# A change to a kernel

A Trainium2 kernel in raw Bass. Each change is traced through the code before it is run; then its result is given, and at the end why.

## The inputs

From the reference program:

~~~python
kernel_name = 'mk_gnn_resnorm_d1_gnn_r32_6c48cc'
~~~

The reference program's inputs, by name, type and shape:

~~~text
x: float32 [3125, 128]
src: int32 [100000]
dst: int32 [100000]
L0_gnn_Wq: float32 [2, 128, 128]
L0_gnn_bq: float32 [2, 128]
L0_gnn_Wk: float32 [2, 128, 128]
L0_gnn_bk: float32 [2, 128]
L0_gnn_Wv: float32 [2, 128, 128]
L0_gnn_bv: float32 [2, 128]
L0_gnn_Wo: float32 [2, 128, 128]
L0_gnn_bo: float32 [2, 128]
L0_gnn_Wpos: float32 [2, 128, 128]
L0_gnn_bpos: float32 [2, 128]
L0_gnn_Wdeg: float32 [2, 1, 128]
L0_gnn_bdeg: float32 [2, 128]
L0_gnn_ln1_g: float32 [2, 128]
L0_gnn_ln1_b: float32 [2, 128]
L0_gnn_ln2_g: float32 [2, 128]
L0_gnn_ln2_b: float32 [2, 128]
L0_gnn_W1: float32 [2, 128, 512]
L0_gnn_b1: float32 [2, 512]
L0_gnn_W2: float32 [2, 512, 128]
L0_gnn_b2: float32 [2, 128]
~~~

## The kernel

This version passes the check below. Parts that the changes do not touch are left out, as marked.

~~~python
import math
import numpy as np
import concourse.bass as bass
from concourse import mybir
from contextlib import ExitStack
F32 = mybir.dt.float32
BF16 = mybir.dt.bfloat16
I32 = mybir.dt.int32
ALU = mybir.AluOpType
ACT = mybir.ActivationFunctionType
AX = mybir.AxisListType
N, E, D, H, L, FF = 3125, 100000, 128, 8, 2, 512
HD = D // H
P = 128
NT = -(-N // P)
NLAST = N - (NT - 1) * P
GC = 8
GE = GC * P
NG = -(-E // GE)
ELAST = E - (NG - 1) * GE
LAST_CHUNKS = -(-ELAST // P)
MW = D + H
SLOTS = 4
ROWS = 3
TURN = 2 * ROWS
UN = 5
TURN_OF_DVE = 12
NU = NT // UN
FC = FF // P
LO = 64
HI = -(-N // (2 * LO)) * 2
EC = NG * GC
ER = E // P
EREST = E - P * ER
HB = 28
NHB = EC // HB
HOTS = 3
ROWS_AT = 3
FOLD_AT = 5
STATS_AT = 3
SCALES_AT = 5
QKV_AT = 9
TAB_PIECES = (0, 6, 12, 18, 22, NT)
FIRST_SLOT, SLOT_END = 24, 48
NSLOT = SLOT_END - FIRST_SLOT
TAIL = 3
PAD = 16
EPS = 1e-5
CLIP = 50.0
SCALE = float(HD) ** 0.5
MEAN_DEG = (E + N) / N
TOFF = 32
FAR = 1 << 20
MAXPAIRS = NG * NT
WORD_BITS = 12
WORD = 1 << WORD_BITS
assert MAXPAIRS + TOFF < WORD and MAXPAIRS * WORD < 1 << 24
assert 2 * SLOT_END + 2 == NG and 2 * FIRST_SLOT % TURN_OF_DVE == 0 and 2 * SLOT_END % TURN_OF_DVE == 0 and 2 * PAD >= NSLOT and NT % UN == 0 and NHB * HB == EC and HB % 2 == 0 and ER < EC and NG % SLOTS == 2
def gnn_program(nc, x_d, src_d, dst_d, W, out_d):
    ctx = ExitStack()
    with ctx:
        def sb(name, shape, dt=F32):
            return ctx.enter_context(nc.sbuf_tensor(name, shape, dt))
        def sem(name):
            return ctx.enter_context(nc.semaphore(name))
        def spread(ap, axis, n):
            new = ap.unsqueeze(axis)
            shape = list(new.shape)
            shape[axis] = n
            return new.broadcast_to(shape)
        def sems(name, n=L):
            return [sem(f"{name}{i}") for i in range(n)]
        x = sb("x", [P, NT, D])
        qkv = sb("qkv", [P, NT, 3 * D])
        q_parts = sb("q_parts", [P, NT, 3 * D], BF16)
        acc = sb("acc", [P, NT, MW])
        x1 = sb("x1", [P, NT, D])
        kv = sb("kv", [P, SLOTS, GC, 2 * D])
        dst_rows = sb("dst_rows", [P, ROWS, GE], I32)
        dst_col = sb("dst_col", [P, GC, NG])
        src_idx = sb("src_idx", [P, GC, NG], I32)
        pair_tab = sb("pair_tab", [1, NG + 2], I32)
        dist = sb("dist", [P, GE], BF16)
        hotT = sb("hotT", [P, 2, GE], BF16)
        hot = sb("hot", [P, 2, GC, P])
        prod = sb("prod", [P, GE])
        dots = sb("dots", [P, GC * H])
        not_nan = sb("not_nan", [P, GC * H])
# ... lines 89 to 138 left out
        def row_buf(k, dt=F32):
            return kv_flat[0:NG, k * GE:(k + 1) * GE].bitcast(dt) if dt != F32 else kv_flat[0:NG, k * GE:(k + 1) * GE]
        src_i, dst_i, src_f, dst_f, dst_back = row_buf(0, I32), row_buf(1, I32), row_buf(2), row_buf(6), row_buf(7)
        ext = sb("ext", [NG, 2])
# ... lines 143 to 150 left out
        def carve(at, *shape):
            names = " ".join(f"d{k}" for k in range(len(shape)))
            sizes = {f"d{k}": n for k, n in enumerate(shape)}
            return qf[:, at:at + math.prod(shape)].rearrange(f"p ({names}) -> p {names}", **sizes)
# ... lines 155 to 171 left out
        ps = ctx.enter_context(nc.psum_tensor("ps", [P, 8, 512], F32))
# ... lines 173 to 179 left out
        def bank(b, n):
            return ps[:, b, 0:n]
        in_slot = {"agT": bank(5, P), "o": bank(5, P), "z1T": bank(5, P), "h": [ps[:, 6, c * P:(c + 1) * P] for c in range(FC)],
                   "y": bank(6, P), "z2T": bank(4, P), "qkv": bank(4, 3 * D)}
        in_tail = [{"agT": bank(2 * f, P), "o": bank(2 * f + 1, P), "z1T": bank(2 * f, P),
# ... lines 185 to 187 left out
        kv_tab = [nc.dram_tensor(f"kv_tab{l}", [NT * P, 2 * D], F32) for l in range(L)]
# ... lines 189 to 256 left out
        agg_done = sems("agg_done")
        evac_done = sems("evac_done")
        rs_done = sems("rs_done")
        ag_done = sems("ag_done")
        agT_ps = sems("agT_ps")
        agT_done = sems("agT_done")
# ... lines 263 to 288 left out
        NCONST = 12
        RAW_LOADS = 16
        KEPT_LOADS = 4
        def pair_words(eng, base):
            read = {}
            def word(d):
                if d not in read:
                    w = eng.value_load(pair_tab[0:1, bass.ds(base + d + 2, 1)], min_val=0, max_val=MAXPAIRS * WORD + WORD - 1)
                    least = 0 if isinstance(base, int) and base + d < 0 else 1
                    read[d] = (eng.snap((w >> WORD_BITS).with_bounds(min_val=least, max_val=MAXPAIRS)),
                               eng.snap((w & (WORD - 1)).with_bounds(min_val=1, max_val=MAXPAIRS + TOFF)))
                return read[d]
            return word
        def tile_of(eng, pr, shift):
            return eng.snap((pr + TOFF - shift).with_bounds(min_val=0, max_val=NT - 1))
        def after(eng, semaphore, n):
            if not isinstance(n, int) or n > 0:
                eng.wait_ge(semaphore, n)
        def not_before(slot, n):
            return not isinstance(slot, int) or slot >= n
        def opens(slot):
            return not isinstance(slot, int) or slot < NSLOT
        def slot_tile(eng, j):
            t = eng.value_load(slot_tab[0:1, bass.ds(j, 1)], min_val=0, max_val=NT - 2)
            return eng.snap(t.with_bounds(min_val=0, max_val=NT - 2))
        def tail_start(eng):
            t = eng.value_load(slot_tab[0:1, NSLOT:NSLOT + 1], min_val=0, max_val=NT - TAIL)
            return eng.snap(t.with_bounds(min_val=0, max_val=NT - TAIL))
        def settle(eng):
            eng.wait_ge(consts, NCONST)
        def wait_for_number(eng, semaphore, n):
            eng.wait_ge(semaphore, n)
            eng.sem_inc(numbers_read, 1)
        def slots_less_tiles(eng):
            return eng.value_load(slot_tab[0:1, NSLOT + 1:NSLOT + 2], min_val=NSLOT - NT + TAIL, max_val=NSLOT)
        def early_number(eng, t):
            return eng.snap(t + slots_less_tiles(eng))
        def tail_number(eng):
            return eng.snap(slots_less_tiles(eng) + (NT - TAIL))
        def at(t):
            return bass.ds(t, 1)
        @block.sync
        def _(sp):
# ... lines 332 to 342 left out
                def load(to, what, done=raw_in):
                    sp.dma_start(to, what).then_inc(done[l], 16)
                load(wpos, W["Wpos"][l])
                for n, k in enumerate(("Wq", "Wk", "Wv")):
                    load(wqkv[:, n * D:(n + 1) * D], W[k][l])
                for n, k in enumerate(("ln1_g", "ln1_b", "ln2_g", "ln2_b", "bpos", "bdeg")):
                    load(vecs[:, l, n:n + 1], W[k][l:l + 1, :].rearrange("a p -> p a"))
                load(vecs[:, l, 6:7], W["Wdeg"][l].rearrange("a p -> p a"))
                for n, k in enumerate(("bq", "bk", "bv")):
                    load(bqkv_row[:, n * D:(n + 1) * D], W[k][l:l + 1, :])
                load(w1, W["W1"][l])
                load(b1_row, W["b1"][l:l + 1, :])
            for l in range(L):
                load(wo[:, l, :], W["Wo"][l], kept_in)
                load(w2[:, l, :, :], W["W2"][l].rearrange("(c p) n -> p c n", p=P), kept_in)
                load(bo_row[:, l, :], W["bo"][l:l + 1, :], kept_in)
                load(b2_row[:, l, :], W["b2"][l:l + 1, :], kept_in)
            table = kv_tab[0][:, :].rearrange("(t p) d -> p t d", p=P)
            for a, b in zip(TAB_PIECES, TAB_PIECES[1:]):
                sp.wait_ge(kv_done, b)
                sp.dma_start(table[:, a:b, :], qkv[:, a:b, D:3 * D]).then_inc(tab_out, 16)
            sp.wait_ge(tab_ready, 1)
            for l in range(L):
                def store(t, s, rows=P):
                    if l < L - 1:
                        to = kv_tab[l + 1][t * P:(t + 1) * P, :] if isinstance(t, int) else kv_tab[l + 1][bass.ds(t * P, P), :]
                        sp.dma_start(to, qkv[:, at(t), D:3 * D].rearrange("p o d -> p (o d)")).then_inc(row_out[l], 16)
                    else:
                        to = out_d[t * P:t * P + rows, :] if isinstance(t, int) else out_d[bass.ds(t * P, P), :]
                        sp.dma_start(to, z2[s][0:rows, :]).then_inc(row_out[l], 16)
                def stored(n):
                    if not isinstance(n, int) or n > 0:
                        wait_for_number(sp, row_out[l], 16 * n)
                def ready(n):
                    wait_for_number(sp, next_done if l < L - 1 else z2_done[l], n)
                for g in range(NG):
                    r = g % ROWS
                    if g >= ROWS:
                        sp.wait_ge(exp_done[l], max(1, g - ROWS))
                    elif l:
                        sp.wait_ge(exp_done[l - 1], NG)
                    rows = min(GE, E - g * GE)
                    sp.dma_start(dst_rows[:, r, 0:rows], dst_d[g * GE:g * GE + rows].partition_broadcast(P)).then_inc(rows_in[l][r], 16)
                    k = (g - 8) // 2
                    if g % 2 == 0 and FIRST_SLOT <= k < SLOT_END:
                        n = k - FIRST_SLOT
                        ready(n + 1)
                        stored(n)
                        store(slot_tile(sp, n), 0)
                for n in range(NSLOT - 3, NSLOT):
                    ready(n + 1)
                    stored(n)
                    store(slot_tile(sp, n), 0)
                start = tail_start(sp)
                with sp.If(start < NT - TAIL):
                    with sp.Fori(start, NT - TAIL) as t:
                        n = early_number(sp, t)
                        ready(n + 1)
                        stored(n)
                        store(t, 0)
                n = tail_number(sp)
                stored(n)
                for f in range(TAIL):
                    t = NT - TAIL + f
                    ready(n + f + 1)
                    store(t, f, N - t * P if t == NT - 1 else P)
                if l == L - 1:
                    stored(n + TAIL)
        @block.gpsimd
        def _(pool):
            pool.iota(lo_ref, pattern=[[2, LO // 2], [1, 2]], base=0, channel_multiplier=0,
                      allow_small_or_imprecise_dtypes=True).then_inc(refs_done, 1)
            pool.memset(x[:, NT - 1, :], 0.0).then_inc(x_clear, 1)
            pool.memset(ident[:, :], 0.0).then_inc(consts, 1)
            pool.wait_ge(consts, 1)
            pool.affine_select(out=ident[:, :], in_=ident[:, :], compare_op=ALU.not_equal, fill=1.0, base=0,
                               pattern=[[-1, P]], channel_multiplier=1).then_inc(consts, 1)
            pool.memset(ones[:, :], 1.0).then_inc(consts, 1)
            pool.memset(shared[:, :], 1.0 / P).then_inc(consts, 1)
            pool.memset(is_node[:, :], 1.0).then_inc(consts, 1)
            pool.memset(zeros[:, :], 0.0).then_inc(consts, 1)
            pool.wait_ge(consts, 6)
            nc.gpsimd.tensor_tensor(centre[:, :], ident[:, :], shared[:, :], ALU.subtract).then_inc(consts, 1)
            pool.affine_select(out=is_node[:, :], in_=is_node[:, :], compare_op=ALU.is_ge, fill=0.0, base=N - 1,
                               pattern=[[-P, NT]], channel_multiplier=-1).then_inc(consts, 1)
            pool.affine_select(out=below[:, :], in_=ones[0:NG, 0:NG], compare_op=ALU.is_ge, fill=0.0, base=-1,
                               pattern=[[1, NG]], channel_multiplier=-1).then_inc(consts, 1)
# ... lines 430 to 438 left out
            for l in range(L):
                if l == 0:
                    pool.wait_ge(tab_out, 16 * NU)
                    pool.wait_ge(cols_read, 2)
                else:
                    pool.wait_ge(tab_ready, 1)
                    wait_for_number(pool, row_out[l - 1], 16 * (tail_number(pool) + TAIL))
                for g in range(NG):
# ... lines 447 to 449 left out
                    elif l == 0 and g == SLOTS - 1:
                        pool.wait_ge(npair_ready, 1)
                    for c in range(LAST_CHUNKS if g == NG - 1 else GC):
                        pool.indirect_dma_start(kv[:, u, c, :], None, kv_tab[l][:, :],
                                                bass.IndirectOffsetOnAxis(ap=src_idx[:, c, at(g)], axis=0)).then_inc(kv_in[l][u], 16)
        @block.scalar
        def _(act):
            links = [0]
            def link(ins):
                links[0] += 1
                ins.then_inc(act_chain, 1)
                act.wait_ge(act_chain, links[0])
            def stats_sd():
                act.wait_ge(mv_done, 3)
                nc.scalar.activation(sd[:, :], var[:, :], ACT.Sqrt, bias=eps_col[:, :]).then_inc(sd_done, 1)
            def normalise(t):
                after(act, tp_done, t - UN + 1)
                nc.scalar.activation(z[:, t % UN, :], x[:, t, :], ACT.Identity,
                                     bias=nmr[:, at(t)], scale=rstd[:, at(t)]).then_inc(z_done, 1)
# ... lines 469 to 508 left out
            for l in range(L):
                def copy_agT(n, s, banks):
                    act.wait_ge(agT_ps[l], n + 1)
                    nc.scalar.activation(agT[s], banks["agT"], ACT.Copy).then_inc(agT_done[l], 1)
                def inverse_root(n, s, which, moments, log, scale):
                    act.wait_ge(moments, n + 1)
                    nc.scalar.activation(spot[:, s, which, 8:9], spot[:, s, which, 7:8], ACT.Ln, bias=eps_col[:, :]).then_inc(log, 1)
                    act.wait_ge(log, n + 1)
                    nc.scalar.activation(spot[:, s, which, 9:10], spot[:, s, which, 8:9], ACT.Exp, scale=-0.5).then_inc(scale, 1)
                def scale_x2(n, s):
                    inverse_root(n, s, 0, x2_moments[l], x2_log[l], x2_scale[l])
                def scale_x3(n, s):
                    inverse_root(n, s, 1, x3_moments[l], x3_log[l], x3_scale[l])
                def copy_z1T(n, s, banks):
                    act.wait_ge(z1T_ps[l], n + 1)
                    nc.scalar.activation(z1T[s], banks["z1T"], ACT.Copy).then_inc(z1T_done[l], 1)
                def gelu(n, s, banks):
                    act.wait_ge(h_ps[l], n + 1)
                    for c in range(FC):
                        last = nc.scalar.activation(hid[s][:, c * P:(c + 1) * P], banks["h"][c], ACT.Gelu, bias=b1f[:, l, c:c + 1])
                    last.then_inc(h_done[l], 1)
                def copy_z2T(n, s, banks):
                    if l < L - 1:
                        act.wait_ge(z2T_ps, n + 1)
                        nc.scalar.activation(z2T[s], banks["z2T"], ACT.Identity, bias=1.0).then_inc(z2T_done, 1)
                def log_and_exp():
                    nc.scalar.preload_act_table_set("natural_log_exp_and_others")
                log_and_exp()
                if l:
                    act.wait_ge(layer_done, l)
                with act.Fori(0, NU) as i:
                    tb = bass.ds(UN * i, UN)
                    if l == 0:
                        act.wait_ge(qkv_done, UN * i + UN)
                    nc.scalar.activation(q_parts[:, tb, 0:D], qkv[:, tb, 0:D], ACT.Copy).then_inc(q_part[0], 1)
                with act.Fori(0, NU) as i:
                    tb = bass.ds(UN * i, UN)
                    act.wait_ge(q_rest, l * NU + i + 1)
                    nc.scalar.activation(q_parts[:, tb, D:2 * D], acc[:, tb, 0:D], ACT.Copy).then_inc(q_part[1], 1)
                act.sem_inc(hotT_used[l], 2)
                act.sem_inc(hotT_ready[l], 1)
                if l == 0:
                    act.wait_ge(tab_ready, 1)
                def one_hots(word, d, r, n):
                    a = word(d - 1)[0]
                    b, shift = word(d)
                    act.wait_ge(rows_in[l][r], 16 * (n + 1))
                    with act.Fori(a, b) as pr:
                        t = tile_of(act, pr, shift)
                        act.wait_ge(hotT_ready[l], pr + 1)
                        nc.scalar.activation(dist[:, :], dst_rows[:, r, :], ACT.Abs, bias=neg_node[:, at(t)]).then_inc(dist_done[l], 1)
                        act.wait_ge(dist_done[l], pr + 1)
                        act.wait_ge(hotT_used[l], pr + 1)
                        nc.scalar.activation(hotT[:, bass.ds(pr % 2, 1), :], dist[:, :], ACT.Relu, bias=1.0, scale=-1.0).then_inc(hotT_ready[l], 1)
                def weights(u, g):
                    act.wait_ge(att_done[l], g + 1)
                    nc.scalar.activation(msg[:, u % 2, :, D:MW], att[:, :].rearrange("p (c h) -> p c h", h=H), ACT.Exp,
                                         scale=1.0 / SCALE)
                    nc.scalar.activation(shares, att[:, :].rearrange("p (c h) -> p c h", h=H), ACT.Exp,
                                         scale=1.0 / SCALE).then_inc(exp_done[l], 1)
                word = pair_words(act, 0)
                one_hots(word, 0, 0, 0)
                act.wait_ge(self_att, l + 1)
                nc.scalar.activation(acc[:, :, D:MW], self_scores.rearrange("p (t h) -> p t h", h=H), ACT.Exp,
                                     scale=1.0 / SCALE).then_inc(self_exp, 1)
                one_hots(word, 1, 1, 0)
                def edge_group(word, d, g, u, r, n, slot=None):
                    even, odd = (slot is not None and u % 2 == k for k in (0, 1))
                    if even and not_before(slot, 1):
                        copy_z1T(slot - 1, 0, in_slot)
                    if even and not_before(slot, 2):
                        copy_z2T(slot - 2, 0, in_slot)
                    weights(u, g)
                    if odd and not_before(slot, 1):
                        scale_x3(slot - 1, 0)
                    if odd and opens(slot):
                        scale_x2(slot, 0)
                    if even and opens(slot):
                        copy_agT(slot, 0, in_slot)
                    if even and not_before(slot, 1):
                        gelu(slot - 1, 0, in_slot)
                        log_and_exp()
                    if not isinstance(g, int) or g + 2 < NG:
                        one_hots(word, d + 2, r, n)
                with act.Fori(0, 2 * FIRST_SLOT // TURN) as i:
                    word = pair_words(act, TURN * i)
                    for u in range(TURN):
                        edge_group(word, u, TURN * i + u, u, (u + 2) % ROWS, TURN // ROWS * i + (u + 2) // ROWS)
                word = pair_words(act, 0)
                for g in range(2 * FIRST_SLOT, 2 * FIRST_SLOT + TURN):
                    edge_group(word, g, g, g, (g + 2) % ROWS, (g + 2) // ROWS, slot=g // 2 - FIRST_SLOT)
                with act.Fori(2 * FIRST_SLOT // TURN + 1, 2 * SLOT_END // TURN) as i:
                    word = pair_words(act, TURN * i)
                    number = act.snap((TURN // 2 * i - FIRST_SLOT).with_bounds(min_val=TURN // 2, max_val=NSLOT - TURN // 2))
                    for u in range(TURN):
                        edge_group(word, u, TURN * i + u, u, (u + 2) % ROWS, TURN // ROWS * i + (u + 2) // ROWS, slot=number + u // 2)
                for g in range(NG - 2, NG):
                    edge_group(None, g, g, g, 0, 0, slot=NSLOT)
                copy_z2T(NSLOT - 1, 0, in_slot)
                start = tail_start(act)
                with act.If(start < NT - TAIL):
                    with act.Fori(start, NT - TAIL) as t:
                        n = early_number(act, t)
                        copy_agT(n, 0, in_slot)
                        scale_x2(n, 0)
                        copy_z1T(n, 0, in_slot)
                        gelu(n, 0, in_slot)
                        log_and_exp()
                        scale_x3(n, 0)
                        copy_z2T(n, 0, in_slot)
                n = tail_number(act)
                for f in range(TAIL):
                    copy_agT(n + f, f, in_tail[f])
                for f in range(TAIL):
                    scale_x2(n + f, f)
                for f in range(TAIL):
                    copy_z1T(n + f, f, in_tail[f])
                for f in range(TAIL):
                    gelu(n + f, f, in_tail[f])
                log_and_exp()
                for f in range(TAIL):
                    scale_x3(n + f, f)
                for f in range(TAIL):
                    copy_z2T(n + f, f, in_tail[f])
        @block.vector
        def _(dve):
            links = [0]
            def link(ins):
                links[0] += 1
                ins.then_inc(chain, 1)
                dve.wait_ge(chain, links[0])
            def tile_stats(t):
                nc.vector.bn_stats(stats[:, at(t), :], x[:, at(t), :]).then_inc(st_done, 1)
            def variance():
                dve.wait_ge(st_done, NT)
                nc.vector.tensor_tensor(half_gap[:, :], stats[:, :, 1], stats[:, :, 4], ALU.subtract)
                nc.vector.tensor_tensor(mean2[:, :], stats[:, :, 1], stats[:, :, 4], ALU.add)
                nc.vector.tensor_tensor(sq_dev[:, :], stats[:, :, 2], stats[:, :, 5], ALU.add).then_inc(mv_done, 1)
                dve.wait_ge(mv_done, 1)
                nc.vector.scalar_tensor_tensor(out=gap2[:, :], in0=half_gap[:, :], scalar=0.25, in1=half_gap[:, :],
                                               op0=ALU.mult, op1=ALU.mult).then_inc(mv_done, 1)
                dve.wait_ge(mv_done, 2)
                nc.vector.scalar_tensor_tensor(out=var[:, :], in0=sq_dev[:, :], scalar=1.0 / D, in1=gap2[:, :],
                                               op0=ALU.mult, op1=ALU.add).then_inc(mv_done, 1)
            def scales():
                dve.wait_ge(sd_done, 1)
                nc.vector.reciprocal(rstd[:, :], sd[:, :]).then_inc(rstd_done, 1)
                dve.wait_ge(rstd_done, 1)
                link(nc.vector.scalar_tensor_tensor(out=nmr[:, :], in0=mean2[:, :], scalar=-0.5, in1=rstd[:, :],
                                                    op0=ALU.mult, op1=ALU.mult))
                nc.vector.tensor_scalar(nmr[:, :], nmr[:, :], 1.0, None, ALU.add).then_inc(nmr_done, 1)
            nc.vector.memset(src_ci[:, ER:EC], -1).then_inc(pad_clear, 1)
            nc.vector.memset(src_i[NG - 2:NG, :], -1).then_inc(rows_clear, 1)
# ... lines 662 to 671 left out
            def hot_block(k):
                dve.wait_ge(hot_used, k + 1)
                for hots, parts, n in ((hot_lo, src_lo, LO), (hot_hi, src_hi, HI)):
                    last = nc.vector.tensor_tensor(hots[k % HOTS].rearrange("p c (n two) -> p c n two", two=2),
                                                   spread(lo_ref[:, 0:n // 2, :], 1, HB),
                                                   spread(parts[:, k * HB:(k + 1) * HB, :], 2, n // 2), ALU.is_equal)
                last.then_inc(hot_ready, 1)
# ... lines 679 to 690 left out
            def slot_words_out():
                low = ps[0:1, 7, 384:384 + NG]
                a, b = 2 * FIRST_SLOT, 2 * SLOT_END
                numbers = lane_row[0:1, FIRST_SLOT:SLOT_END]
                for buf in slot_f:
                    link(nc.vector.memset(buf[:, 0:PAD], 1.0 - FIRST_SLOT))
                least = slot_f[0][:, PAD:PAD + NSLOT]
                link(nc.vector.tensor_copy(least, low[:, a - 1:b - 1:2]))
# ... lines 699 to 707 left out
                last = slot_row[:, NSLOT:NSLOT + 1]
                link(nc.vector.tensor_scalar(last, last, float(NT - TAIL), None, ALU.min))
                for g in range(2 * SLOT_END - 1, NG):
                    link(nc.vector.tensor_tensor(last, last, low[:, g:g + 1], ALU.min))
                link(nc.vector.tensor_scalar(slot_row[:, NSLOT + 1:NSLOT + 2], last, -1.0, float(NSLOT), ALU.mult, ALU.add))
# ... lines 713 to 746 left out
            dve.wait_ge(deg_sd, 1)
            link(nc.vector.tensor_scalar(dcol[:, 2:3], dcol[:, 1:2], 1e-6, None, ALU.add))
            link(nc.vector.reciprocal(dcol[:, 3:4], dcol[:, 2:3]))
            link(nc.vector.tensor_scalar(degn[:, :], dev[:, :], dcol[:, 3:4], None, ALU.mult))
            for t in range(NT):
                dve.wait_ge(qkv_ps, t + 1)
# ... lines 753 to 763 left out
            for l in range(L):
                def blocks():
                    return dve.Fori(0, NU)
                def rest(tb):
                    return acc[:, tb, 0:D]
# ... lines 769 to 797 left out
                link(nc.vector.tensor_copy(lanes, lane_row[:, :]))
                dve.sem_inc(evac_done[l], 2)
                def evacuate(end, shift):
                    t = tile_of(dve, end - 1, shift)
                    dve.wait_ge(agg_done[l], end)
                    dve.wait_ge(evac_done[l], end + 1)
                    nc.vector.tensor_tensor(acc[:, at(t), :], acc[:, at(t), :],
                                            agg.unsqueeze(1), ALU.add).then_inc(evac_done[l], 1)
                def one_hot(u, g, t):
                    nc.vector.scalar_tensor_tensor(out=hot[:, u % 2, :, :], in0=dst_col[:, :, at(g)].broadcast_to([P, GC, P]),
                                                   scalar=neg_base[:, at(t)], in1=spread(lanes, 1, GC),
                                                   op0=ALU.add, op1=ALU.is_equal).then_inc(hot_done[l], 1)
                def further_tiles(u, g, a, b, shift):
                    with dve.If(b > a + 1):
                        with dve.Fori(a + 1, b) as pr:
                            dve.wait_ge(agg_done[l], pr)
                            one_hot(u, g, tile_of(dve, pr, shift))
                            evacuate(pr, shift)
                x_in_l = x if l == 0 else x1
                def share_out(t, n, s):
                    nc.vector.reciprocal(rsum[:, s, :], acc[:, at(t), D:MW].rearrange("p o h -> p (o h)")).then_inc(rs_done[l], 1)
                    dve.wait_ge(rs_done[l], n + 1)
                    nc.vector.tensor_tensor(ag[s].rearrange("p (h d) -> p h d", d=HD),
                                            acc[:, at(t), 0:D].rearrange("p o (h d) -> p (o h) d", d=HD),
                                            spread(rsum[:, s, :], 2, HD), ALU.mult).then_inc(ag_done[l], 1)
                def moments(n, s, which, source, summed, stats_done, moments_done):
                    settle(dve)
                    dve.wait_ge(summed, n + 1)
                    nc.vector.bn_stats(spot[:, s, which, 0:6], source).then_inc(stats_done, 1)
                    settle(dve)
                    dve.wait_ge(stats_done, n + 1)
                    nc.vector.bn_aggr(spot[:, s, which, 6:8], spot[:, s, which, 0:6]).then_inc(moments_done, 1)
                def add_attention(t, n, s, banks):
                    dve.wait_ge(o_ps[l], n + 1)
                    nc.vector.tensor_tensor(x2[s].unsqueeze(1), x_in_l[:, at(t), :], banks["o"].unsqueeze(1), ALU.add).then_inc(x2_sum[l], 1)
                    moments(n, s, 0, x2[s], x2_sum[l], x2_stats[l], x2_moments[l])
                def normalise_x2(n, s):
                    dve.wait_ge(x2_scale[l], n + 1)
                    nc.vector.tensor_scalar(z1[s], x2[s], spot[:, s, 0, 6:7], spot[:, s, 0, 9:10],
                                            ALU.subtract, ALU.mult).then_inc(z1_done[l], 1)
                def add_ffn(t, n, s, banks):
                    dve.wait_ge(y_ps[l], n + 1)
                    if l < L - 1:
                        nc.vector.tensor_tensor(x1[:, at(t), :], x2[s].unsqueeze(1), banks["y"].unsqueeze(1), ALU.add).then_inc(x3_sum[l], 1)
                        moments(n, s, 1, x1[:, at(t), :].rearrange("p o d -> p (o d)"), x3_sum[l], x3_stats[l], x3_moments[l])
                    else:
                        nc.vector.tensor_tensor(x3[s], x2[s], banks["y"], ALU.add).then_inc(x3_sum[l], 1)
                        dve.wait_ge(x3_sum[l], n + 1)
                        nc.vector.tensor_tensor(x3[s].unsqueeze(1), x3[s].unsqueeze(1), x[:, at(t), :], ALU.add).then_inc(x3_first, 1)
                        moments(n, s, 1, x3[s], x3_first, x3_stats[l], x3_moments[l])
                def normalise_x3(t, n, s, before=None):
                    dve.wait_ge(x3_scale[l], n + 1)
                    if l < L - 1:
                        source = x1[:, at(t), :]
                    else:
                        source = x3[s].unsqueeze(1)
                        before = n if before is None else before
                        if not isinstance(before, int) or before > 0:
                            dve.wait_ge(row_out[l], 16 * before)
                    nc.vector.tensor_scalar(z2[s].unsqueeze(1), source, spot[:, s, 1, 6:7], spot[:, s, 1, 9:10],
                                            ALU.subtract, ALU.mult).then_inc(z2_done[l], 1)
                def next_row(t, n, s, banks, before=None):
                    if l < L - 1:
                        dve.wait_ge(next_ps, n + 1)
                        before = n if before is None else before
                        if not isinstance(before, int) or before > 0:
                            dve.wait_ge(row_out[l], 16 * before)
                        nc.vector.scalar_tensor_tensor(out=qkv[:, at(t), :], in0=degw[:, l + 1, :].unsqueeze(1), scalar=degn[:, at(t)],
                                                       in1=banks["qkv"].unsqueeze(1), op0=ALU.mult, op1=ALU.add).then_inc(next_done, 1)
                def edge_group(u, i, g, word, d, ahead=True, slot=None):
                    half = msg[:, u % 2, :, :]
                    b, shift = word(d)
                    even, odd = (slot is not None and u % 2 == k for k in (0, 1))
                    last_group = isinstance(g, int) and g == NG - 1
                    dve.wait_ge(kv_in[l][u], 16 * (GC * i + (LAST_CHUNKS if last_group else GC)))
                    dve.wait_ge(hotT_used[l], b + 2)
                    nc.vector.tensor_tensor(prod[:, :].rearrange("p (c d) -> p c d", d=D), kv[:, u, :, 0:D],
                                            qd.rearrange("p (c d) -> p c d", d=D), ALU.mult).then_inc(prod_done[l], 1)
                    dve.wait_ge(prod_done[l], g + 1)
                    nc.vector.tensor_reduce(dots[:, :], prod[:, :].rearrange("p (n d) -> p n d", d=HD), AX.X, ALU.add).then_inc(dot_done[l], 1)
                    dve.wait_ge(dot_done[l], g + 1)
                    nc.vector.tensor_tensor(not_nan[:, :], dots[:, :], dots[:, :], ALU.is_equal)
                    nc.vector.tensor_scalar(clipped[:, :], dots[:, :], CLIP * SCALE, -CLIP * SCALE, ALU.min, ALU.max).then_inc(mask_done[l], 1)
                    dve.wait_ge(mask_done[l], g + 1)
                    nc.vector.tensor_tensor(att[:, :], clipped[:, :], not_nan[:, :], ALU.mult).then_inc(att_done[l], 1)
                    if even and opens(slot):
                        share_out(slot_tile(dve, slot), slot, 0)
                        wait_for_number(dve, ag_done[l], slot + 1)
                    if odd and not_before(slot, 1):
                        passed = slot_tile(dve, slot - 1)
                        add_ffn(passed, slot - 1, 0, in_slot)
                    if odd and opens(slot):
                        add_attention(slot_tile(dve, slot), slot, 0, in_slot)
                    a, last_shift = word(d - 1)
                    opened = isinstance(g, int) and g == 0
                    if not opened:
                        further_tiles(u + 1, g - 1, word(d - 2)[0], a, last_shift)
                    one_hot(u, g, tile_of(dve, a, shift))
                    if ahead:
                        word(d + 1)
                    dve.wait_ge(exp_done[l], g + 1)
                    nc.vector.tensor_tensor(half[:, :, 0:D].rearrange("p c (h d) -> p c h d", d=HD),
                                            kv[:, u, :, D:2 * D].rearrange("p c (h d) -> p c h d", d=HD),
                                            spread(shares, 3, HD), ALU.mult).then_inc(msg_done[l], 1)
                    if not opened:
                        evacuate(a, last_shift)
                    if odd and not_before(slot, 1):
                        normalise_x3(passed, slot - 1, 0)
                    if odd and opens(slot):
                        normalise_x2(slot, 0)
                    if even and not_before(slot, 2):
                        next_row(slot_tile(dve, slot - 2), slot - 2, 0, in_slot)
                word = pair_words(dve, 0)
                for g in range(SLOTS):
                    edge_group(g, 0, g, word, g)
                with dve.Fori(1, 2 * FIRST_SLOT // SLOTS) as i:
                    word = pair_words(dve, SLOTS * i)
                    for u in range(SLOTS):
                        edge_group(u, i, SLOTS * i + u, word, u, ahead=u < SLOTS - 1)
                word = pair_words(dve, 0)
                for g in range(2 * FIRST_SLOT, 2 * FIRST_SLOT + TURN_OF_DVE):
                    edge_group(g % SLOTS, g // SLOTS, g, word, g, slot=g // 2 - FIRST_SLOT)
                with dve.Fori(2 * FIRST_SLOT // TURN_OF_DVE + 1, 2 * SLOT_END // TURN_OF_DVE) as i:
                    word = pair_words(dve, TURN_OF_DVE * i)
                    number = dve.snap((TURN_OF_DVE // 2 * i - FIRST_SLOT).with_bounds(min_val=TURN_OF_DVE // 2, max_val=NSLOT - TURN_OF_DVE // 2))
                    for u in range(TURN_OF_DVE):
                        edge_group(u % SLOTS, TURN_OF_DVE // SLOTS * i + u // SLOTS, TURN_OF_DVE * i + u, word, u, ahead=u < TURN_OF_DVE - 1, slot=number + u // 2)
                word = pair_words(dve, 0)
                for g in range(NG - 2, NG):
                    edge_group(g % SLOTS, g // SLOTS, g, word, g, ahead=g < NG - 1, slot=NSLOT)
                next_row(slot_tile(dve, NSLOT - 1), NSLOT - 1, 0, in_slot)
                end, shift = word(NG - 1)
                further_tiles(NG - 1, NG - 1, word(NG - 2)[0], end, shift)
                evacuate(end, shift)
                settle(dve)
                dve.wait_ge(evac_done[l], end + 2)
                start = tail_start(dve)
                with dve.If(start < NT - TAIL):
                    with dve.Fori(start, NT - TAIL) as t:
                        n = early_number(dve, t)
                        share_out(t, n, 0)
                        add_attention(t, n, 0, in_slot)
                        normalise_x2(n, 0)
                        add_ffn(t, n, 0, in_slot)
                        normalise_x3(t, n, 0)
                        next_row(t, n, 0, in_slot)
                n = tail_number(dve)
                tail = [(NT - TAIL + f, n + f, f) for f in range(TAIL)]
                for t, m, f in tail:
                    share_out(t, m, f)
                for t, m, f in tail:
                    add_attention(t, m, f, in_tail[f])
                for t, m, f in tail:
                    normalise_x2(m, f)
# ... lines 952 to 955 left out
                for t, m, f in tail:
                    next_row(t, m, f, in_tail[f], before=n)
                if l < L - 1:
                    dve.wait_ge(next_done, n + TAIL)
                    dve.sem_inc(layer_done, 1)
        @block.tensor
        def _(pe):
            MM = nc.tensor.matmul
# ... lines 964 to 966 left out
            def count(k):
                pe.wait_ge(hot_ready, k + 1)
                for c in range(0, HB, 2):
                    last = MM(cnt, hot_lo[k % HOTS][:, c:c + 2, :], hot_hi[k % HOTS][:, c:c + 2, :], start=False, stop=True, skip_group_check=True)
                last.then_inc(hot_used, 1)
            def row_transposes():
                pe.wait_ge(src_rows, 2)
                for which, bank, done in ((src_f, 0, src_T), (dst_f, 2, dst_T)):
                    for c in range(GC):
                        last = nc.tensor.transpose(ps[:, bank + c // 4, (c % 4) * NG:(c % 4 + 1) * NG], which[:, c * P:(c + 1) * P], ident[0:NG, 0:NG])
                    last.then_inc(done, 1)
            def pair_sums():
                pe.wait_ge(consts, NCONST)
                pe.wait_ge(npair_ready, 1)
                MM(ps[0:1, 7, 128:128 + NG], npair[:, :], below[:, :], start=True, stop=True)
                MM(ps[0:1, 7, 256:256 + NG], npair[:, :], ident[0:NG, 0:NG], start=True, stop=True)
                MM(ps[0:1, 7, 384:384 + NG], tiles[:, 0:1], ident[0:NG, 0:NG], start=True, stop=True).then_inc(pair_ps, 1)
            def fold_transpose(l):
                pe.wait_ge(f_pos, l + 1)
                after(pe, f_done, l)
                nc.tensor.transpose(ps[:, 5, 0:P], pos1, ident[:, :])
                MM(ps[:, 5, P:P + 1], pos1, vecs[:, l, 1:2], start=True, stop=True).then_inc(f_posT_ps, 1)
            def fold_weights(l):
                pe.wait_ge(f_posT, l + 1)
                MM(ps[:, 6, 0:3 * D], posT, wqkv, start=True, stop=True).then_inc(f_w_ps, 1)
            def fold_biases(l):
                pe.wait_ge(f_cols, l + 1)
                pe.wait_ge(f_w, l + 1)
                MM(ps[:, 7, 0:3 * D], centre[:, :], w_scaled, start=True, stop=False)
                MM(ps[:, 7, 0:3 * D], c_bc, wqkv, start=False, stop=False)
                MM(ps[:, 7, 0:3 * D], shared[0:1, :], bqkv_row, start=False, stop=True)
                MM(ps[:, 5, 0:3 * D], wd_bc, wqkv, start=True, stop=True)
                for c in range(FC):
                    MM(ps[:, 6, c:c + 1], w1[:, c * P:(c + 1) * P], vecs[:, l, 3:4], start=True, stop=False)
                    last = MM(ps[:, 6, c:c + 1], b1_row[:, c * P:(c + 1) * P], ones[0:1, 0:1], start=False, stop=True)
                last.then_inc(f_b_ps, 1)
            def first_transpose(t):
                pe.wait_ge(z_done, t + 1)
                after(pe, zT_done, t - 1)
                nc.tensor.transpose(tp_first[t % 2], z[:, t % UN, :], ident[:, :]).then_inc(tp_done, 1)
# ... lines 1007 to 1037 left out
            for l in range(L):
                pe.wait_ge(kept_in[l], 16 * KEPT_LOADS)
                def transpose_ag(n, s, banks):
                    pe.wait_ge(ag_done[l], n + 1)
                    nc.tensor.transpose(banks["agT"], ag[s], ident[:, :]).then_inc(agT_ps[l], 1)
                def project_out(n, s, banks):
                    pe.wait_ge(agT_done[l], n + 1)
                    MM(banks["o"], agT[s], wo[:, l, :], start=True, stop=False)
                    MM(banks["o"], ones[0:1, :], bo_row[:, l, :], start=False, stop=True).then_inc(o_ps[l], 1)
                def transpose_z1(n, s, banks):
                    pe.wait_ge(z1_done[l], n + 1)
                    nc.tensor.transpose(banks["z1T"], z1[s], ident[:, :]).then_inc(z1T_ps[l], 1)
                def hidden(n, s, banks):
                    pe.wait_ge(z1T_done[l], n + 1)
                    for c in range(FC):
                        last = MM(banks["h"][c], w1g[:, l, c * P:(c + 1) * P], z1T[s], start=True, stop=True)
                    last.then_inc(h_ps[l], 1)
                def project_ffn(n, s, banks):
                    pe.wait_ge(h_done[l], n + 1)
                    for c in range(FC):
                        MM(banks["y"], hid[s][:, c * P:(c + 1) * P], w2[:, l, c, :], start=(c == 0), stop=False)
                    MM(banks["y"], ones[0:1, :], b2_row[:, l, :], start=False, stop=True).then_inc(y_ps[l], 1)
                def transpose_z2(n, s, banks):
                    if l < L - 1:
                        pe.wait_ge(z2_done[l], n + 1)
                        nc.tensor.transpose(banks["z2T"], z2[s], ident[:, :]).then_inc(z2T_ps, 1)
                def project_next(n, s, banks):
                    if l < L - 1:
                        pe.wait_ge(z2T_done, n + 1)
                        MM(banks["qkv"], z2T[s], wfold[:, l + 1, :], start=True, stop=True).then_inc(next_ps, 1)
                def gather_q(u, g, a, b, shift):
                    if not (isinstance(g, int) and g == 0):
                        pe.wait_ge(prod_done[l], g)
                    def gather_pair(pr, first):
                        t = tile_of(pe, pr, shift)
                        pe.wait_ge(hotT_ready[l], pr + 2)
                        for c in range(GC):
                            for k in range(3):
                                last = MM(qd[:, c * P:(c + 1) * P], hotT[:, bass.ds(pr % 2, 1), c * P:(c + 1) * P],
                                          q_parts[:, at(t), k * D:(k + 1) * D], start=first and c % 4 == 0 and k == 0,
                                          stop=True, skip_group_check=True)
                        last.then_inc(hotT_used[l], 1)
                    gather_pair(a, True)
                    with pe.If(b > a + 1):
                        with pe.Fori(a + 1, b) as pr:
                            gather_pair(pr, False)
                def sum_pair(u, pr):
                    pe.wait_ge(hot_done[l], pr + 1)
                    pe.wait_ge(evac_done[l], pr + 2)
                    for c in range(GC):
                        last = MM(agg, hot[:, u % 2, c, :], msg[:, u % 2, c, :], start=(c == 0), stop=(c == GC - 1))
                    last.then_inc(agg_done[l], 1)
                def sum_further(u, a, b):
                    with pe.If(b > a + 1):
                        with pe.Fori(a + 1, b) as pr:
                            sum_pair(u, pr)
                def pe_group(u, g, word, d, more=True, slot=None):
                    even, odd = (slot is not None and u % 2 == k for k in (0, 1))
                    if more:
                        gather_q(u + 1, g + 1, word(d)[0], *word(d + 1))
                    if not (isinstance(g, int) and g == 0):
                        sum_further(u + 1, word(d - 2)[0], word(d - 1)[0])
                    if even and not_before(slot, 1):
                        hidden(slot - 1, 0, in_slot)
                    if even and opens(slot):
                        transpose_ag(slot, 0, in_slot)
                    if even and not_before(slot, 2):
                        project_next(slot - 2, 0, in_slot)
                    pe.wait_ge(msg_done[l], g + 1)
                    sum_pair(u, word(d - 1)[0])
                    if even and not_before(slot, 1):
                        project_ffn(slot - 1, 0, in_slot)
                    if even and opens(slot):
                        project_out(slot, 0, in_slot)
                    if odd and not_before(slot, 1):
                        transpose_z2(slot - 1, 0, in_slot)
                    if odd and opens(slot):
                        transpose_z1(slot, 0, in_slot)
                word = pair_words(pe, 0)
                pe.wait_ge(q_part[2], l * NU + NU)
                gather_q(0, 0, word(-1)[0], *word(0))
                for g in range(SLOTS):
                    pe_group(g, g, word, g)
                with pe.Fori(1, 2 * FIRST_SLOT // SLOTS) as i:
                    word = pair_words(pe, SLOTS * i)
                    for u in range(SLOTS):
                        pe_group(u, SLOTS * i + u, word, u)
                word = pair_words(pe, 0)
                for g in range(2 * FIRST_SLOT, 2 * FIRST_SLOT + SLOTS):
                    pe_group(g % SLOTS, g, word, g, slot=g // 2 - FIRST_SLOT)
                with pe.Fori(2 * FIRST_SLOT // SLOTS + 1, NG // SLOTS) as i:
                    word = pair_words(pe, SLOTS * i)
                    number = pe.snap((SLOTS // 2 * i - FIRST_SLOT).with_bounds(min_val=SLOTS // 2, max_val=NSLOT - SLOTS // 2))
                    for u in range(SLOTS):
                        pe_group(u, SLOTS * i + u, word, u, slot=number + u // 2)
                word = pair_words(pe, 0)
                for g in range(NG - 2, NG):
                    pe_group(g % SLOTS, g, word, g, more=g < NG - 1, slot=NSLOT)
                project_next(NSLOT - 1, 0, in_slot)
                sum_further(1, word(NG - 2)[0], word(NG - 1)[0])
                start = tail_start(pe)
                with pe.If(start < NT - TAIL):
                    with pe.Fori(start, NT - TAIL) as t:
                        n = early_number(pe, t)
                        for part in (transpose_ag, project_out, transpose_z1, hidden, project_ffn, transpose_z2, project_next):
                            part(n, 0, in_slot)
                n = tail_number(pe)
                for part in (transpose_ag, project_out, transpose_z1, hidden, project_ffn, transpose_z2, project_next):
                    for f in range(TAIL):
                        part(n + f, f, in_tail[f])
_WEIGHTS = ["Wq", "bq", "Wk", "bk", "Wv", "bv", "Wo", "bo", "Wpos", "bpos", "Wdeg", "bdeg",
            "ln1_g", "ln1_b", "ln2_g", "ln2_b", "W1", "b1", "W2", "b2"]
def kernel(**inputs):
# ... lines 1151 to 1156 left out
    def given(name):
        a = _np.ascontiguousarray(inputs[name])
        arrays[f"in_{name}"] = a
        return nc.dram_tensor(f"in_{name}", a.shape, _mybir.dt.from_np(a.dtype), kind="ExternalInput").ap()
    x, src, dst = given("x"), given("src"), given("dst")
    weights = {k: given(f"L0_gnn_{k}") for k in _WEIGHTS}
    out = nc.dram_tensor("out_0", (N, D), _mybir.dt.float32, kind="ExternalOutput").ap()
# ... lines 1164 to 1167 left out
~~~

## The check

Each version is built for the chip and then run in the instruction-level simulator with its race detector on. The run must end, and the outputs must be finite and agree with the reference within bounds. A version can fail by a data race, a semaphore race, a deadlock, NaN or inf, wrong values, a read of memory that it has not written, or a refusal by the build. The simulator fills memory that was never written with NaN and refuses most reads of bytes that still belong to an earlier tile.

## Change 1, to the kernel above

~~~diff
--- before.py
+++ after.py
@@ -43,7 +43,7 @@
 TAB_PIECES = (0, 6, 12, 18, 22, NT)
 FIRST_SLOT, SLOT_END = 24, 48
 NSLOT = SLOT_END - FIRST_SLOT
-TAIL = 3
+TAIL = 2
 PAD = 16
 EPS = 1e-5
 CLIP = 50.0
@@ -383,8 +383,8 @@
                         sp.wait_ge(exp_done[l - 1], NG)
                     rows = min(GE, E - g * GE)
                     sp.dma_start(dst_rows[:, r, 0:rows], dst_d[g * GE:g * GE + rows].partition_broadcast(P)).then_inc(rows_in[l][r], 16)
-                    k = (g - 8) // 2
-                    if g % 2 == 0 and FIRST_SLOT <= k < SLOT_END:
+                    k, step = divmod(g - (9 if l < L - 1 else 8), 2)
+                    if step == 0 and FIRST_SLOT <= k < SLOT_END:
                         n = k - FIRST_SLOT
                         ready(n + 1)
                         stored(n)
@@ -574,19 +574,20 @@
                 one_hots(word, 1, 1, 0)
                 def edge_group(word, d, g, u, r, n, slot=None):
                     even, odd = (slot is not None and u % 2 == k for k in (0, 1))
+                    if even and not_before(slot, 2):
+                        copy_z2T(slot - 2, 0, in_slot)
                     if even and not_before(slot, 1):
                         copy_z1T(slot - 1, 0, in_slot)
-                    if even and not_before(slot, 2):
-                        copy_z2T(slot - 2, 0, in_slot)
                     weights(u, g)
                     if odd and not_before(slot, 1):
                         scale_x3(slot - 1, 0)
                     if odd and opens(slot):
                         scale_x2(slot, 0)
+                    if even and not_before(slot, 1):
+                        gelu(slot - 1, 0, in_slot)
                     if even and opens(slot):
                         copy_agT(slot, 0, in_slot)
                     if even and not_before(slot, 1):
-                        gelu(slot - 1, 0, in_slot)
                         log_and_exp()
                     if not isinstance(g, int) or g + 2 < NG:
                         one_hots(word, d + 2, r, n)
@@ -873,6 +874,12 @@
                     dve.wait_ge(hotT_used[l], b + 2)
                     nc.vector.tensor_tensor(prod[:, :].rearrange("p (c d) -> p c d", d=D), kv[:, u, :, 0:D],
                                             qd.rearrange("p (c d) -> p c d", d=D), ALU.mult).then_inc(prod_done[l], 1)
+                    if slot is not None and opens(slot):
+                        current = slot_tile(dve, slot)
+                    if odd and not_before(slot, 1):
+                        passed = slot_tile(dve, slot - 1)
+                    if odd and not_before(slot, 2):
+                        finished = slot_tile(dve, slot - 2)
                     dve.wait_ge(prod_done[l], g + 1)
                     nc.vector.tensor_reduce(dots[:, :], prod[:, :].rearrange("p (n d) -> p n d", d=HD), AX.X, ALU.add).then_inc(dot_done[l], 1)
                     dve.wait_ge(dot_done[l], g + 1)
@@ -880,33 +887,33 @@
                     nc.vector.tensor_scalar(clipped[:, :], dots[:, :], CLIP * SCALE, -CLIP * SCALE, ALU.min, ALU.max).then_inc(mask_done[l], 1)
                     dve.wait_ge(mask_done[l], g + 1)
                     nc.vector.tensor_tensor(att[:, :], clipped[:, :], not_nan[:, :], ALU.mult).then_inc(att_done[l], 1)
-                    if even and opens(slot):
-                        share_out(slot_tile(dve, slot), slot, 0)
-                        wait_for_number(dve, ag_done[l], slot + 1)
                     if odd and not_before(slot, 1):
-                        passed = slot_tile(dve, slot - 1)
                         add_ffn(passed, slot - 1, 0, in_slot)
                     if odd and opens(slot):
-                        add_attention(slot_tile(dve, slot), slot, 0, in_slot)
+                        add_attention(current, slot, 0, in_slot)
+                    if odd and not_before(slot, 2):
+                        next_row(finished, slot - 2, 0, in_slot)
                     a, last_shift = word(d - 1)
                     opened = isinstance(g, int) and g == 0
                     if not opened:
                         further_tiles(u + 1, g - 1, word(d - 2)[0], a, last_shift)
                     one_hot(u, g, tile_of(dve, a, shift))
+                    if even and opens(slot):
+                        share_out(current, slot, 0)
                     if ahead:
                         word(d + 1)
                     dve.wait_ge(exp_done[l], g + 1)
                     nc.vector.tensor_tensor(half[:, :, 0:D].rearrange("p c (h d) -> p c h d", d=HD),
                                             kv[:, u, :, D:2 * D].rearrange("p c (h d) -> p c h d", d=HD),
                                             spread(shares, 3, HD), ALU.mult).then_inc(msg_done[l], 1)
+                    if even and opens(slot):
+                        dve.wait_ge(ag_done[l], slot + 1)
                     if not opened:
                         evacuate(a, last_shift)
                     if odd and not_before(slot, 1):
                         normalise_x3(passed, slot - 1, 0)
                     if odd and opens(slot):
                         normalise_x2(slot, 0)
-                    if even and not_before(slot, 2):
-                        next_row(slot_tile(dve, slot - 2), slot - 2, 0, in_slot)
                 word = pair_words(dve, 0)
                 for g in range(SLOTS):
                     edge_group(g, 0, g, word, g)
@@ -1097,12 +1104,12 @@
                         gather_q(u + 1, g + 1, word(d)[0], *word(d + 1))
                     if not (isinstance(g, int) and g == 0):
                         sum_further(u + 1, word(d - 2)[0], word(d - 1)[0])
+                    if even and not_before(slot, 2):
+                        project_next(slot - 2, 0, in_slot)
                     if even and not_before(slot, 1):
                         hidden(slot - 1, 0, in_slot)
                     if even and opens(slot):
                         transpose_ag(slot, 0, in_slot)
-                    if even and not_before(slot, 2):
-                        project_next(slot - 2, 0, in_slot)
                     pe.wait_ge(msg_done[l], g + 1)
                     sum_pair(u, word(d - 1)[0])
                     if even and not_before(slot, 1):
~~~

### Trace

1. Diff, in order.
 - `TAIL` 3→2: slot words, `in_tail` banks, tail loops on sync, scalar, vector and tensor, bounds in `tail_start` and `slots_less_tiles`.
 - sync: the store of slot n moves from g=56+2n to g=57+2n, in layer 0 only.
 - scalar: `copy_z2T` before `copy_z1T`; `gelu` before `copy_agT` (banks 4, 5, 6).
 - vector: slot tile loads hoisted as `current`, `passed`, `finished`; `share_out` moved after `one_hot`; the `ag_done` wait moved after the message multiply and no longer followed by `sem_inc(numbers_read, 1)`; `next_row(slot-2)` moved from the end of the even group to the odd group, before `further_tiles`.
 - tensor: `project_next(slot-2)` now before `hidden` and `transpose_ag`.

2. TAIL arithmetic. N=3125 gives NT=25, so NT-TAIL=23. `last` is clamped by `min(last, 23)`, so `slots_less` = 24-last ≥ 1, which equals `min_val=NSLOT - NT + TAIL` = 1. With start=23, `tail_number` = 1+23 = 24, the 24 slots already counted. With start=22, the early loop runs t=22 with number 22+2=24, then the tail begins at 2+23=25. The tail does tiles 23 and 24; `slot_tile` still allows up to 23. The pool's wait becomes 16*(tail_number+2), which equals the stores issued. Parts of `slot_words_out` and `in_tail` are left out. The visible tail loops drop f=2, and `NT - TAIL + f` moves each remaining f up one tile.

3. Does any tile lose its work? Formerly tile 22 was always in the tail. Now a slot or the early loop must do it. `tail_start` is reduced by `low` of the groups from 2*SLOT_END-1 on, and the early loop fills start..22 on sync, scalar, vector and tensor alike. The coverage arithmetic agrees across the four.

4. Sync, layer 0. `divmod(g - 9, 2)` with step 0 picks odd g: g=57 gives k=24, n=0; g=77 gives n=10; g=97 gives k=44, n=20. The loop `range(NSLOT - 3, NSLOT)` adds 21, 22, 23. In layer 1, g=56 gives n=0 and g=96 gives n=20. All 24 are stored once in each layer.

5. Can sync and vector block each other? `next_row(m)` now runs in vector group 48+2(m+2)+1 = 53+2m and waits `row_out` ≥ 16m, thus for store m-1. Sync issues that at g=55+2m after `exp_done` ≥ 52+2m, the exponent of group 51+2m, which vector has passed. It needs `next_done` ≥ m, from group 51+2m. In turn store m at g=57+2m needs vector to pass group 53+2m; row loads through 57+2m are already issued by then, and scalar in group 53+2m only needs rows of 55+2m. Concretely, m=1: next_row in group 55, store 0 at 57; store 1 at 59 after `next_done`≥2. No cycle. For the slot and early-loop stores, `stored(n)` keeps one `row_out` store in flight, so its waits are not met by mixed increments.

6. Bank 4. Is qkv still being read by the moved `next_row` when `transpose_z2` overwrites it? In odd group of slot s, vector runs `next_row(s-2)`, then `one_hot`, message, `evacuate`, then `normalise_x3(s-1)`, which increments `z2_done`. Tensor's `transpose_z2(s-1)` waits `z2_done` ≥ s. The Trainium skill states that the vector queue is strict FIFO, but also that FIFO alone does not make data visible. A firmer chain exists here: `one_hot` follows `next_row`; its `hot_done` is waited by `sum_pair`, whose `agg_done` is waited by `evacuate` before `normalise_x3`. The Vector pipeline drains before the next operation starts, so the bank read precedes that chain. At the other side `project_next` waits `z2T_done`, so scalar has left bank 4, and `next_row` waits `next_ps`. Slot 2, g=53: waits 1, and project_next(0) ran in group 52. Slot 24, g=97: next_row(22); then the separate call does 23, after transpose_z2(23) in group 97.

7. Banks 5 and 6. `transpose_ag(s)` overwrites z1T in bank 5; `hidden(s-1)` waits `z1T_done` immediately before it, still in that order. `gelu(s-1)` reads bank 6 and `project_ffn` waits `h_done`. `project_out` waits `agT_done`. Attention output o was read by `add_attention(s-1)` before `z1_done`, which leads through `transpose_z1` and `copy_z1T` to `hidden(s-1)`. These orders hold.

8. Even group, wait cycle? Scalar: z2T, z1T, weights, gelu, agT. Tensor: gather, sum_further, project_next, hidden, transpose_ag, wait message. The two z copies need only the odd group before. `gelu` needs `hidden`, before `transpose_ag`. `copy_agT` needs `share_out`, which sits after `further_tiles` and `one_hot`; `further_tiles` needs `sum_further`, earlier on tensor than `transpose_ag`. Message needs weights. All the edges run forward. In the next odd group, `y_ps` and `o_ps` come from tensor's even group once message and `evacuate` finish. No cycle.

9. `share_out` later: is its tile final and unshared? Tiles evacuated by `further_tiles` in group g belong to group g-1 or later tiles than the slot's; moving the read later can only see more finished sums. Its own `rs_done` wait covers `rsum`. `ag` was last read by transpose_ag(s-1), which precedes the `o_ps` that add_attention(s-1) waited for.

10. Does dropping `sem_inc(numbers_read, 1)` matter? No printed line waits on `numbers_read`. The bare dynamic wait is followed by `tile_of` and two more dynamic waits, then a Vector instruction. Tensor's `msg_done`, `hot_done`, `evac_done` sequence has three such waits too, and `gather_q` has a wait before `tile_of`. No branch now follows the wait directly. How the builder handles a dynamic wait there is not stated, so a little doubt stays.

11. New names. `current` is set for `opens(slot)`, in both parities, before `share_out` and `add_attention`; for slot=24 neither uses it. `passed` and `finished` are set under the same conditions as their uses. They live across `further_tiles` as registers; `passed` already did. In layer 1 `next_row` emits nothing and `finished` is an idle load.

12. Scalar tables: `copy_agT` uses Copy between Gelu and `log_and_exp`; the Trainium skill puts copy in every set. The preload still precedes the next Exp and Ln.

13. Buffers. z2T[0] is rewritten only after transpose_z2(s-2), which tensor issues after project_next(s-3); z1T likewise after hidden(s-2). hid is rewritten after `h_ps`, which follows project_ffn(s-2). qkv rows of a repeated tile are guarded by `row_out`.

14. Weighing: no fault was followed to a failure. The riskiest new access is the odd-group `next_row` read of bank 4 against `transpose_z2`, closed by `pe.wait_ge(z2_done[l], n + 1)` behind `normalise_x3`. Residual doubt lies in the unseen slot words and register use. The forecast is a pass.

Verdict before the run: it passes the check (chance of passing: 82 in 100).

### Result

The version failed with a data race.

~~~text
RaceCondition: Single-core race (core 0)
READ(acc) without proper synchronization with prior op WRITE(acc) which is DVE instruction #951, but this READ is only synchronized with DVE instructions through #948.
Prior Instruction I-12668 : DVE TensorTensor out=[dt.float32@acc_set:R[DVE_tmp_12677][[3400, 128], [1, 136]]] in=[dt.float32@acc_set:R[DVE_tmp_12677][[3400, 128], [1, 136]], dt.float32@ps_set+1024:[[4096, 128], [1, 136]]] op=AluOpType.add  update:S[evac_done0]++1
Current Instruction I-12696 : DVE Reciprocal out=[dt.float32@rsum_set:[[16, 128], [1, 8]]] in=[dt.float32@acc_set:R[DVE_tmp_12703][[3400, 128], [1, 8]]]  update:S[rs_done0]++1
~~~

## Trying a fix

The message names two Vector instructions: the `evacuate` add I-12668, #951, writes `acc`; the first `share_out` instruction, reciprocal I-12696, reads `acc` at another register offset. That read is ordered only through #948, likely the clipping `tensor_scalar` behind the `mask_done` wait. Change 1 moved `share_out` below `further_tiles`, which evacuates pairs of group g-1, and nothing waits on the last of them. Step 9 argues from tile order and supplies no completion wait. `evac_done` starts at 2 and gains one per pair, so a repair needs at least a+1 before the read. With no further tile, the previous group already brought the count there. Waiting beside the moved call keeps its new place. Later writes stay behind the `ag_done` wait; the final loops already wait for end+2.

~~~diff
--- before.py
+++ after.py
@@ -900,4 +900,5 @@
                     one_hot(u, g, tile_of(dve, a, shift))
                     if even and opens(slot):
+                        dve.wait_ge(evac_done[l], a + 1)
                         share_out(current, slot, 0)
                     if ahead:
~~~

The added wait covers every evacuation issued before `share_out`, and Vector itself has already issued all the adds it counts, so it adds no cycle. It uses the same threshold that `evacuate(a, last_shift)` waits for later. The risks are one more register-valued wait ahead of the reciprocal, and a second fault in the left-out slot words or tail lines. The orders around the moved `next_row` hold, so a pass is more likely. Chance of passing: 77 in 100.

The patched version passed the check.

The pass confirms that the missing wait was the whole refusal; the patched version was not run on a chip. The patch cures the fault: `evac_done` now orders the read after every evacuation issued before it. `share_out` keeps its new place, and the rest of the change stays. What it gives up is freedom to start the reciprocal before the last evacuation in `further_tiles` completes.

## Why change 1 failed

The message gives the rule: issue order on Vector does not count as synchronization. Before the change, `share_out` stood above `further_tiles`, and the `mask_done` wait covered the previous group's evacuations. The Trainium skill's Vector page likewise calls a same-engine read-after-write unsafe, yet it measured one intervening Vector operation removing the stale read. Here `one_hot` always intervenes, so a stale read on a chip is unlikely, though without the wait nothing promises it.

The trace in hindsight. Step 9 went wrong. It asked whether the tile is "final and unshared" and answered that "moving the read later can only see more finished sums". That takes an evacuation issued earlier on Vector as finished, and argues from which tiles are written instead of naming a wait that covers the write. Step 6 had already noted that FIFO "alone does not make data visible".

Listing the waits between `evacuate(pr, shift)` and the reciprocal would have shown the gap. `prod_done`, `dot_done` and `mask_done` all stand before `further_tiles`, and `rs_done` follows the reciprocal. The `evac_done` wait of the last pass through the loop covers only the evacuation before it.

Step 6 also leaned on the pipeline drain, though a next Vector operation that is not held starts before the pipe is empty. Its semaphore chain has a false link too: `evacuate(a, last_shift)` waits for `agg_done` ≥ a, the sum of the pair before the one whose `one_hot` the group has just issued. Without further tiles, that wait does not reach past `next_row`. The order holds by another path: in the same odd group, tensor's `sum_pair` waits for that `one_hot`'s `hot_done` before tensor reaches `transpose_z2`. Step 11 is wrong that `finished` lives across `further_tiles`: `next_row` uses it before that block.

To carry over. When a read is moved past a block on the same engine, such as Vector, that may write the same bytes, name the wait or the explicit drain that covers that block's last such write. Offsets held in registers leave the overlap possible. A wait that stands before the block does not cover the block's writes.
